# A change to a kernel

A Trainium2 kernel in Tile for eight cores. Each change is traced through the code before it is run; then its result is given, and at the end why.

## The inputs

From the reference program:

~~~python
kernel_name = 'mk_seq_postln_d1_jaxref_r8_38d937'
~~~

The reference program's inputs, by name, type and shape, before any split over the cores:

~~~text
L0_attn_u: bfloat16 [4, 1024, 128]
L0_attn_W_in: bfloat16 [256, 128]
L0_attn_log_lambda: bfloat16 [256]
L0_attn_W_out: bfloat16 [128, 256]
L0_attn_D: bfloat16 [128]
L0_ffn_ln1_w: bfloat16 [128]
L0_ffn_ln2_w: bfloat16 [128]
L0_ffn_Wq: bfloat16 [128, 128]
L0_ffn_bq: bfloat16 [128]
L0_ffn_Wk: bfloat16 [128, 32]
L0_ffn_bk: bfloat16 [32]
L0_ffn_Wv: bfloat16 [128, 32]
L0_ffn_bv: bfloat16 [32]
L0_ffn_qn_w: bfloat16 [8]
L0_ffn_kn_w: bfloat16 [8]
L0_ffn_Wg: bfloat16 [8, 8]
L0_ffn_bg: bfloat16 [8]
L0_ffn_Wo: bfloat16 [128, 128]
L0_ffn_bo: bfloat16 [128]
L0_ffn_Wr: bfloat16 [128, 8]
L0_ffn_br: bfloat16 [8]
L0_ffn_W1: bfloat16 [8, 128, 512]
L0_ffn_b1: bfloat16 [8, 512]
L0_ffn_W2: bfloat16 [8, 256, 128]
L0_ffn_b2: bfloat16 [8, 128]
~~~

## The kernel

This version passes the check below.

~~~python
import numpy as np
import ml_dtypes
import concourse.bass as bass
from concourse import mybir
BF = mybir.dt.bfloat16
F32 = mybir.dt.float32
I32 = mybir.dt.int32
ACTF = mybir.ActivationFunctionType
ALU = mybir.AluOpType
P = 128
NEG = -1.0e30
FILL = 368
LIM = 60.0
LIM_BITS = int(np.float32((LIM / 8.0 ** 0.5) ** 0.5).view(np.int32))
def input_shard_spec():
    return {"L0_attn_u": (("core_a", "core_b"), None, None)}
def _tables():
    inv_freq = 1.0 / 10000.0 ** (np.arange(0, 8, 2, dtype=np.float64) / 8.0)
    rope = np.zeros((2, P, 4, 2, 3, 8), np.float32)
    p = np.arange(P)
    for par in range(2):
        for c in range(4):
            toks = [256 * c + 2 * p + par]
            for b in range(2):
                toks.append(128 * (2 * c + b) + 2 * (p % 64) + np.where(p < 64, par, 1 - par))
            for h in range(3):
                f = toks[h][:, None] * inv_freq[None, :]
                rope[par, :, c, 0, h, :] = np.concatenate([np.cos(f), np.cos(f)], 1)
                rope[par, :, c, 1, h, :] = np.concatenate([-np.sin(f), np.sin(f)], 1)
    causal = np.zeros((2, P, P), np.float32)
    for par in range(2):
        keys = 2 * (p % 64) + np.where(p < 64, par, 1 - par)
        causal[par] = np.where(keys[None, :] <= 2 * (p[:, None] % 64) + par, 0.0, NEG)
    bdmask = (p[:, None] // 8 == p[None, :] // 8).astype(np.float32)
    rep = (np.arange(8)[:, None] == p[None, :] % 8).astype(np.float32)
    keep = np.where(causal[:, 0:64] == 0.0, 3.0e38, 0.0).transpose(0, 2, 1)
    return rope, causal, keep, bdmask, rep
def kernel(tc, ins, outs):
    nc = tc.nc
    bf = ml_dtypes.bfloat16
    rope_np, causal_np, keep_np, bd_np, rep_np = _tables()
    rk_np = np.concatenate([rope_np.reshape(2, P, 192), causal_np, keep_np], 2)
    rope_d = nc.inline_tensor(rk_np.astype(bf), "rope_c")
    bd_d = nc.inline_tensor(bd_np.astype(bf), "bd_c")
    rep_d = nc.inline_tensor(rep_np.astype(bf), "rep_c")
    u, W_in, ll, W_out, D = (ins["L0_attn_" + n] for n in ("u", "W_in", "log_lambda", "W_out", "D"))
    (ln1_w, ln2_w, Wq, bq, Wk, bk, Wv, bv, qn_w, kn_w, Wg, bg, Wo, bo, Wr, br, W1, b1, W2, b2) = (
        ins["L0_ffn_" + n]
        for n in "ln1_w ln2_w Wq bq Wk bk Wv bv qn_w kn_w Wg bg Wo bo Wr br W1 b1 W2 b2".split()
    )
    out = outs[0]
    E_ = mybir.EngineType
    V, S, G, T = nc.vector, nc.scalar, nc.gpsimd, nc.tensor
    def col(ap):
        return ap[:].unsqueeze(1)
    def row(ap, n=P):
        return ap[:].partition_broadcast(n)
    with (
        tc.sbuf_pool(name="const", bufs=1) as cp,
        tc.sbuf_pool(name="work", bufs=2) as wp,
        tc.sbuf_pool(name="pt", bufs=4) as pp,
        tc.psum_pool(name="ps_s", bufs=2) as ps_s,
        tc.psum_pool(name="ps_a", bufs=1) as ps_a,
        tc.psum_pool(name="ps_m", bufs=3) as ps_m,
    ):
        def mm(o, l, r, start=True, stop=True, **k):
            return T.matmul(o, l, r, start=start, stop=stop, skip_group_check=True, **k)
        def psm(shape, dt=F32):
            return ps_m.tile(shape, dt, name="psm", tag="psm")
        def ct(shape, dt, name):
            return cp.tile(shape, dt, name=name)
        u_nat = ct([P, 8, P], BF, "u_nat")
        uv = u[0].rearrange("(b p) d -> p b d", p=P)
        win_nat = ct([P, 2, P], BF, "win_nat")
        wout_nat = ct([P, P, 2], BF, "wout_nat")
        llt = ct([P, 2], BF, "llt")
        Dt = ct([P, 1], BF, "Dt")
        l1 = ct([P, 2], BF, "l1")
        wqkv_n = ct([P, 192], BF, "wqkv_n")
        bqkv = ct([P, 192], BF, "bqkv")
        wqk = ct([P, 2, 8], BF, "wqk")
        rk = ct([P, 384], BF, "rk")
        sm8 = ct([8, 12], BF, "sm8")
        eyeb = ct([P, P], BF, "eyeb")
        eye = ct([P, P], F32, "eye")
        onec = ct([P, 1], BF, "onec")
        epsc = ct([P, 3], F32, "epsc")
        qpd = ct([P, 4, 4, 128], BF, "qpd")
        kpd = ct([P, 8, 128], BF, "kpd")
        vaug = ct([P, 8, 4, 9], BF, "vaug")
        lam = ct([P, 2], F32, "lam")
        oml = ct([P, 2], F32, "oml")
        el = ct([P, 2], F32, "el")
        winT = ct([P, 256], BF, "winT")
        uT = ct([P, 4, 2, 64, 2], BF, "uT")
        xs = [ct([P, 4, 2, 64, 2], BF, f"xs{h}") for h in range(2)]
        KT = ct([P, 8, 4, P], BF, "KT")
        Q4 = ct([P, 4, 4, P], BF, "Q4")
        x1b = ct([P, 4, P], F32, "x1b")
        x1s = ct([P, 4, P], F32, "x1s")
        rope = ct([P, 4, 2, 24, 8], BF, "rope")
        w8 = ct([P, 8], F32, "w8")
        woc = ct([P, 2, P], BF, "woc")
        wot = ct([P, 2, P], F32, "wot")
        wom = ct([P, 2], F32, "wom")
        Df = ct([P, 2], F32, "Df")
        dc = ct([P, P], BF, "dc")
        l1f = ct([P, 2], F32, "l1f")
        wqkv = ct([P, 192], BF, "wqkv")
        rep = ct([8, P], BF, "rep")
        bdm = ct([P, P], BF, "bdm")
        bo_b = ct([P, P], BF, "bo_b")
        wo_n = ct([P, P], BF, "wo_n")
        wr_n = ct([P, 8], BF, "wr_n")
        br_b = ct([P, 8], BF, "br_b")
        w1 = ct([P, 8, 512], BF, "w1")
        w2 = ct([P, 8, 2, P], BF, "w2")
        b1p = ct([16, 512], BF, "b1p")
        b2p = ct([16, P], BF, "b2p")
        wmax = ct([1, 1], F32, "wmax")
        run = ct([P, 9], F32, "run")
        tri = ct([P, 2, P], F32, "tri")
        smax = ct([P, 4, 16], F32, "smax")
        wz = ct([P, 512], BF, "wz")
        wgr = ct([8, 16, 8], BF, "wgr")
        wgbd = ct([P, P], BF, "wgbd")
        bgn = ct([P, 1], F32, "bgn")
        wrf = ct([P, 8], F32, "wrf")
        gather = [ct([P, 8, P], BF, f"gather{c}") for c in range(4)]
        mine = [ct([P, P], BF, f"mine{c}") for c in range(4)]
        rkv = rk[:, 0:192].rearrange("p (c t h d) -> p c t h d", c=4, t=2, h=3)
        kpv = kpd[:].rearrange("p b (g r) -> p b g r", g=4)
        qpv = qpd[:].rearrange("p c j (g r) -> p c (j g) r", g=4)
        spar = nc.gpsimd.partition_id() % 2
        tpar = nc.tensor.partition_id() % 2
        tpar = nc.tensor.snap(tpar)
        toth = nc.tensor.snap(1 - tpar)
        def half(t, c, sel):
            return t[:, c, :, :, bass.ds(sel, 1)]
        def loads():
            D_ = nc.sync.dma_start
            D_(out=u_nat[:, 0:2, :], in_=uv[:, 0:2, :])
            nc.scalar.dma_start(out=wqk[:, 1, :], in_=row(kn_w))
            D_(out=wqk[:, 0, :], in_=row(qn_w))
            nc.scalar.dma_start(out=llt[:], in_=ll[:].rearrange("(p h) -> p h", h=2))
            D_(out=win_nat[:], in_=W_in[:, :].rearrange("(p h) d -> p h d", h=2))
            S.preload_act_table_set("natural_log_exp_and_others")
            D_(out=wout_nat[:], in_=W_out[:, :].rearrange("d (p h) -> d p h", h=2))
            nc.gpsimd.dma_start(
                out=rk[:], in_=rope_d[bass.ds(spar, 1), :, :].rearrange("o p a -> (o p) a"),
            )
            G.memset(qpd[:, 2:4], 0.0)
            D_(out=Dt[:], in_=col(D))
            D_(out=u_nat[:, 2:4, :], in_=uv[:, 2:4, :])
            D_(out=wqkv_n[:, 0:128], in_=Wq[:, :])
            D_(out=wqkv_n[:, 128:160], in_=Wk[:, :])
            D_(out=wqkv_n[:, 160:192], in_=Wv[:, :])
            D_(out=l1[:, 0:1], in_=col(ln1_w))
            D_(out=u_nat[:, 4:6, :], in_=uv[:, 4:6, :])
            D_(out=bqkv[:, 0:128], in_=row(bq))
            D_(out=bqkv[:, 128:160], in_=row(bk))
            D_(out=bqkv[:, 160:192], in_=row(bv))
            D_(out=u_nat[:, 6:8, :], in_=uv[:, 6:8, :])
            D_(out=sm8[:, 2:3], in_=col(bg))
            D_(out=sm8[:, 3:11], in_=Wg[:, :])
            D_(out=rep[:], in_=rep_d[:, :])
            D_(out=bdm[:], in_=bd_d[:, :])
            D_(out=l1[:, 1:2], in_=col(ln2_w))
            D_(out=bo_b[:], in_=row(bo))
            D_(out=wo_n[:], in_=Wo[:, :])
            D_(out=wr_n[:], in_=Wr[:, :])
            D_(out=br_b[:], in_=row(br))
            D_(out=w1[:], in_=W1[:, :, :].rearrange("e d f -> d e f"))
            D_(out=w2[:], in_=W2[:, :, :].rearrange("e (h f) d -> f e h d", h=2))
            D_(out=b1p[0:8, :], in_=b1[:, :])
            D_(out=b2p[8:16, :], in_=b2[:, :])
        def expand_rope(c):
            for t in range(2):
                wr_ = wp.tile([P, 1, 8], F32, name="wr_")
                G.tensor_tensor(wr_[:, 0, :], rkv[:, c, t, 0, :], w8[:], ALU.mult)
                G.tensor_copy(rope[:, c, t, 0:16, :], wr_[:].to_broadcast([P, 16, 8]))
            for t in range(2):
                G.tensor_copy(
                    rope[:, c, t, 16:24, :].rearrange("p (b g) d -> p b g d", b=2),
                    rkv[:, c, t, 1:3, :].unsqueeze(2).to_broadcast([P, 2, 4, 8]),
                )
        heads = {}
        def head_in(c):
            pt = psm([P, 1024], BF)
            for b in range(2):
                T.transpose(pt[:, 128 * b : 128 * b + 128], u_nat[:, 2 * c + b, :], eyeb[:])
            S.activation(uT[:, c].rearrange("p a b c -> p (a b c)"), pt[:, 0:256], ACTF.Copy)
        def head_proj(c):
            heads[c] = up = ps_s.tile([P, 2, 256], F32, name="hd", tag="sps")
            for h in range(2):
                mm(up[:, h, :], winT[:, 128 * h : 128 * h + 128], uT[:, c].rearrange("p a b c -> p (a b c)"))
        def head_out(c):
            up = cp.tile([P, 2, 256], F32, name=f"up{c}")
            S.activation(up[:], heads[c][:], ACTF.Copy)
            heads[c] = up
        def scan(c, h):
            up = heads[c]
            init = 0.0 if c == 0 else xs[h][:, c - 1, 1, 63, 1:2]
            V.tensor_tensor_scan(
                xs[h][:, c].rearrange("p a b c -> p (a b c)"),
                lam[:, h : h + 1].to_broadcast([P, 256]),
                up[:, h, :], init, ALU.mult, ALU.add,
            )
        def prep(c, lite=False):
            yield 0
            zc = psm([P, 512])
            zcv = zc[:, 0:256].rearrange("p (b s i) -> p b s i", b=2, s=2)
            sels = ((0, tpar), (1, toth))
            for s_, sel in sels:
                mm(zcv[:, :, s_, :], dc[:], half(uT, c, sel), start=(s_ == 0), stop=False)
                mm(zcv[:, :, s_, :], eyeb[:], half(uT, c, sel), start=False, stop=False)
            for h in range(2):
                for s_, sel in sels:
                    mm(zcv[:, :, s_, :], woc[:, h, :], half(xs[h], c, sel), start=False, stop=(h == 1))
            yield 1
            z32 = wp.tile([P, 2, 2, 64], F32, name="z32")
            zv = z32[:].rearrange("p a b c -> p (a b c)")
            if c < 2:
                S.activation(zv, zc[:, 0:256], ACTF.Copy)
            else:
                V.tensor_copy(zv, zc[:, 0:256])
            yield 0
            zof = wp.tile([P, 2, 64], F32, name="zof")
            zcb = wp.tile([P, 3, 2, 64], BF, name="zcb")
            zcv2 = zcb[:].rearrange("p k b i -> p k (b i)")
            zsq = wp.tile([P, 3, 2, 64], BF, name="zsq")
            zsv = zsq[:].rearrange("p k b i -> p k (b i)")
            V.tensor_copy(zcb[:, 0:2].rearrange("p k b i -> p (k b i)"), zv)
            if c < 2:
                S.activation(zsq[:, 0:2].rearrange("p k b i -> p (k b i)"), zv, ACTF.Square)
            else:
                V.tensor_tensor(zsq[:, 0:2].rearrange("p k b i -> p (k b i)"), zv, zv, ALU.mult)
            V.tensor_copy(zcb[:, 2], zcb[:, 0:2, 0, :])
            V.tensor_copy(zsq[:, 2], zsq[:, 0:2, 0, :])
            G.tensor_copy(zof[:], z32[:, :, 0, :])
            yield 1
            qk = zc
            st = zc[:, 256:259]
            zo = zc[:, 260:388]
            for b in range(2):
                mm(st[:, b : b + 1], zsv[:, b], onec[:])
            for b in range(2):
                o = qk[:, 128:256].rearrange("p (t b n) -> p b t n", t=2, b=2)[:, b]
                mm(o, zcv2[:, b], wqkv[:, 128:192].rearrange("p (t n) -> p t n", t=2))
            mm(qk[:, 0:128], zcv2[:, 2], wqkv[:, 0:128])
            mm(st[:, 2:3], zsv[:, 2], onec[:])
            if c >= 2 and not lite:
                T.transpose(zo, zof[:].rearrange("p b i -> p (b i)"), eye[:])
            yield 1
            vv = wp.tile([P, 4], F32, name="vv")
            S.activation(vv[:, 0:3], st, ACTF.Ln, scale=1.0 + 1e-6, bias=epsc[:, 0:1])
            av = wp.tile([P, 4], F32, name="av")
            S.activation(av[:, 0:3], vv[:, 0:3], ACTF.Exp, scale=-0.5)
            S.activation(vv[:, 3:4], st[:, 2:3], ACTF.Ln, bias=epsc[:, 1:2])
            S.activation(av[:, 3:4], vv[:, 3:4], ACTF.Exp, scale=-0.5)
            yield 1
            yield 2
            X = wp.tile([P, 192], BF, name="X")
            V.scalar_tensor_tensor(X[:, 0:128], qk[:, 0:128], av[:, 2:3], bqkv[:, 0:128], ALU.mult, ALU.add)
            for b in range(2):
                V.scalar_tensor_tensor(
                    X[:, 128 + 32 * b : 160 + 32 * b], qk[:, 128 + 32 * b : 160 + 32 * b], av[:, b : b + 1],
                    bqkv[:, 128:160], ALU.mult, ALU.add,
                )
            sq = wp.tile([P, 192], BF, name="sq")
            V.tensor_tensor(sq[:], X[:], X[:], ALU.mult)
            t1 = wp.tile([P, 192], BF, name="t1")
            V.tensor_tensor(t1[:], X[:], rope[:, c, 0].rearrange("p h d -> p (h d)"), ALU.mult)
            ss = wp.tile([P, 24], F32, name="ss")
            V.tensor_reduce(ss[:], sq[:].rearrange("p (h d) -> p h d", d=8), mybir.AxisListType.X, ALU.add)
            for b in range(2):
                V.scalar_tensor_tensor(
                    vaug[:, 2 * c + b, :, 0:8],
                    qk[:, 192 + 32 * b : 224 + 32 * b].rearrange("p (g d) -> p g d", d=8), av[:, b : b + 1],
                    bqkv[:, 160:192].rearrange("p (g d) -> p g d", d=8), ALU.mult, ALU.add,
                )
            yield 1
            if c < 2 and not lite:
                T.transpose(zo, zof[:].rearrange("p b i -> p (b i)"), eye[:])
            t2 = wp.tile([P, 192], BF, name="t2")
            t2v = t2[:].rearrange("p (h a d) -> p h a d", a=2, d=4)
            Xv = X[:].rearrange("p (h a d) -> p h a d", a=2, d=4)
            rv = rope[:, c, 1].rearrange("p h (a d) -> p h a d", a=2)
            for a in range(2):
                V.tensor_tensor(t2v[:, :, a, :], Xv[:, :, 1 - a, :], rv[:, :, a, :], ALU.mult)
            V.tensor_tensor(t1[:], t1[:], t2[:], ALU.add)
            yield 1
            yield 2
            S.activation(ss[:], ss[:], ACTF.Ln, scale=1.0 / 8, bias=epsc[:, 2:3])
            rr = wp.tile([P, 24], F32, name="rr")
            S.activation(rr[:], ss[:], ACTF.Exp, scale=-0.5)
            yield 1
            yield 2
            V.tensor_tensor(
                kpv[:, 2 * c : 2 * c + 2, :, 0:8],
                t1[:, 128:192].rearrange("p (b g d) -> p b g d", b=2, d=8),
                rr[:, 16:24].rearrange("p (b g) -> p b g", b=2).unsqueeze(3).to_broadcast([P, 2, 4, 8]),
                ALU.mult,
            )
            V.tensor_tensor(
                qpd[:, c].rearrange("p j (g r) -> p j g r", g=4)[:, :, :, 0:8],
                t1[:, 0:128].rearrange("p (g j d) -> p j g d", j=4, d=8),
                rr[:, 0:16].rearrange("p (g j) -> p j g", j=4).unsqueeze(3).to_broadcast([P, 4, 4, 8]),
                ALU.mult,
            )
            if c and not lite:
                V.tensor_scalar(x1s[:, c, :], zo, av[:, 3:4], None, ALU.mult)
            yield 1
            tk = psm([P, 1024], BF)
            if c == 0:
                tq = ps_s.tile([P, 2, 512], F32, name="tq", tag="sps")[:, 0, :].bitcast(BF)
            elif c == 1:
                tq = psm([P, 1024], BF)
            else:
                tq = tk[:, 256:768]
            for b in range(2):
                T.transpose(tk[:, 128 * b : 128 * b + 128], kpd[:, 2 * c + b, :], eyeb[:])
            for j in range(4):
                T.transpose(tq[:, 128 * j : 128 * j + 128], qpd[:, c, j, :], eyeb[:])
            yield 1
            def keys(g):
                r = slice(32 * g, 32 * g + 32)
                o, i = KT[r, 2 * c : 2 * c + 2, g, :], tk[r, 0:256].rearrange("p (b k) -> p b k", b=2)
                if c == 0 and g < 2:
                    S.activation(o, i, ACTF.Copy)
                else:
                    V.tensor_copy(o, i)
            keys(0)
            keys(1)
            if c == 1:
                S.activation(Q4[:, c].rearrange("p j q -> p (j q)"), tq[:, 0:512], ACTF.Copy)
            else:
                V.tensor_copy(Q4[:, c].rearrange("p j q -> p (j q)"), tq[:, 0:512])
            keys(2)
            keys(3)
            if c == 0 and not lite:
                V.tensor_scalar(x1s[:, c, :], zo, av[:, 3:4], None, ALU.mult)
            yield 1
        units = [(c, kb, gp) for c in range(4) for kb in range(2 * c + 2) for gp in range(2)]
        accs, prs, Os, spss = {}, {}, {}, {}
        busy = []
        def late(i):
            c, kb, gp = units[i]
            return kb >= 2 * c and (0 < c < 3)
        def score(i):
            c, kb, gp = units[i]
            q0 = 64 if kb == 2 * c + 1 else 0
            sps = spss[i] = ps_s.tile([P, 2, 4, P], F32, name="sps", tag="sps")
            for gi in range(2):
                mm(sps[:, gi, :, q0:128], KT[:, kb, 2 * gp + gi, :], Q4[:, c, :, q0:128], stop=kb < 2 * c or late(i))
                if kb >= 2 * c and not late(i):
                    mm(sps[:, gi, :, q0 : q0 + 64], rk[:, 192:320],
                       eyeb[:, 0:64].unsqueeze(1).to_broadcast([P, 4, 64]), start=False)
        def score_bound():
            V.tensor_reduce(wmax[:], wqk[0:1].rearrange("p a b -> p (a b)"), mybir.AxisListType.X, ALU.max,
                            apply_absolute_value=True)
        def big_scores():
            v = nc.values_load(wmax[:].bitcast(I32), engines=[E_.PE, E_.Activation, E_.DVE, E_.Pool])
            return v > LIM_BITS
        def row_max(c):
            for j in range(4):
                for b in range(c + 1):
                    t = ps_s.tile([P, 2, 4, P], F32, name="smx", tag="sps")
                    for k in range(2):
                        mm(t[:, k], Q4[:, c, j, :], KT[:, 2 * b + k, :, :])
                    if b == c:
                        V.tensor_tensor(t[:], t[:], tri[:].unsqueeze(2).to_broadcast([P, 2, 4, P]), ALU.add)
                    V.tensor_reduce(
                        smax[:, b, 4 * j : 4 * j + 4], t[:].rearrange("p b g k -> p g b k"), mybir.AxisListType.XY, ALU.max,
                    )
            V.tensor_reduce(
                qpv[:, c, :, 8], smax[:, 0 : c + 1, :].rearrange("p b h -> p h b"), mybir.AxisListType.X, ALU.max, negate=True,
            )
        def expo(i):
            c, kb, gp = units[i]
            q0 = 64 if kb == 2 * c + 1 else 0
            sps = spss.pop(i)
            pr = prs[i] = pp.tile([P, 2, 4, P], BF, name="pr")
            S.activation(
                pr[:].rearrange("p a j q -> p (a j) q")[:, :, q0:128],
                sps[:].rearrange("p a j q -> p (a j) q")[:, :, q0:128],
                ACTF.Exp,
            )
            if late(i):
                dq = pr[:].rearrange("p a j q -> p (a j) q")[:, :, q0 : q0 + 64]
                G.tensor_tensor(dq.bitcast(mybir.dt.int16), dq.bitcast(mybir.dt.int16),
                                rk[:, 320:384].bitcast(mybir.dt.int16).unsqueeze(1).to_broadcast([P, 8, 64]), ALU.min)
        def fill(c, k=1):
            for _ in range(k):
                mm(accs[c][:, 144 : 144 + FILL], eyeb[:], wz[:, 0:FILL], start=False, stop=False)
        def weigh(i):
            c, kb, gp = units[i]
            q0 = 64 if kb == 2 * c + 1 else 0
            pr = prs.pop(i)
            if c not in accs:
                accs[c] = ps_a.tile([P, 512], F32, name="acc", tag="acc")
            acc = accs[c][:, 0:144].rearrange("p (h d) -> p h d", d=9)
            last = kb == 2 * c + 1
            for gi in range(2):
                g = 2 * gp + gi
                for j in range(4):
                    mm(
                        acc[q0:128, 4 * g + j, :], pr[:, gi, j, q0:128], vaug[:, kb, g, :],
                        start=(kb == 0 and g == 0 and j == 0), stop=last,
                    )
            if busy:
                busy.clear()
            elif not (last and (gp == 1 or c == 3)):
                fill(c)
            if last and gp == 1:
                rden = wp.tile([P, 16], F32, name="rden")
                V.reciprocal(rden[:], acc[:, :, 8])
                O = Os[c] = wp.tile([P, 16, 8], BF, name="O")
                V.tensor_tensor(O[:], acc[:, :, 0:8], rden[:].unsqueeze(2).to_broadcast([P, 16, 8]), ALU.mult)
        def post(c):
            O = Os.pop(c)
            tail = c == 3
            def idle(k):
                if tail:
                    fill(3, k)
            pa = psm([P, 512])
            oT_ = pa[:, 0:64].bitcast(BF)
            T.transpose(oT_, O[:].rearrange("p h d -> p (h d)"), eyeb[:])
            G.tensor_tensor(x1b[:, c, :], x1s[:, c, :], bo_b[:], ALU.add)
            yield 1
            OT = wp.tile([P, P], BF, name="OT")
            V.tensor_copy(OT[:], oT_)
            yield 1
            gp_ = pa[:, 128:256]
            mm(gp_, wgbd[:], OT[:])
            xT = ps_s.tile([P, 512], F32, name="xT", tag="sps")[:, 0:128] if tail else pa[:, 0:128]
            if tail:
                mm(xT, x1b[:, c, :], eye[:], start=True, stop=False)
            idle(5)
            yield 1
            tg = wp.tile([P, P], F32, name="tg")
            S.activation(tg[:], gp_, ACTF.Exp, bias=bgn[:], scale=-1.0)
            yield 0 if tail else 1
            S.activation(tg[:], tg[:], ACTF.Ln, bias=1.0)
            yield 0
            S.activation(tg[:], tg[:], ACTF.Exp, scale=-1.0)
            yield 1
            if tail:
                yield 2
            og = wp.tile([P, P], BF, name="og")
            V.tensor_tensor(og[:], tg[:], OT[:], ALU.mult)
            yield 1
            if not tail:
                mm(xT, x1b[:, c, :], eye[:], start=True, stop=False)
            mm(xT, wo_n[:], og[:], start=False, stop=True)
            ao = pa[:, 256:384]
            mm(ao, og[:], wo_n[:])
            idle(2)
            yield 1
            xTf = wp.tile([P, P], F32, name="xTf")
            S.activation(xTf[:], xT, ACTF.Copy)
            x2 = wp.tile([P, P], F32, name="x2")
            V.tensor_tensor(x2[:], ao, x1b[:, c, :], ALU.add)
            junk = wp.tile([P, P], F32, name="junk")
            ms = wp.tile([P, 1], F32, name="ms")
            V.tensor_tensor_reduce(
                out=junk[:], in0=x2[:], in1=x2[:], op0=ALU.mult, op1=ALU.add, scale=1.0 / P, scalar=1e-6,
                accum_out=ms[:],
            )
            yield 1
            yield 2
            xTb = wp.tile([P, P], BF, name="xTb")
            V.tensor_scalar(xTb[:], xTf[:], l1f[:, 1:2], None, ALU.mult)
            lg = pa[:, 384:392]
            mm(lg, xTf[:], wrf[:])
            idle(5)
            r2 = wp.tile([P, 1], F32, name="r2")
            lm = wp.tile([P, 1], F32, name="lm")
            s2 = wp.tile([P, 1], F32, name="s2")
            S.activation(lm[:], ms[:], ACTF.Ln)
            S.activation(r2[:], lm[:], ACTF.Exp, scale=-0.5)
            S.activation(s2[:], lm[:], ACTF.Exp, scale=0.5)
            x12 = wp.tile([P, P], F32, name="x12")
            G.tensor_tensor(x12[:], x1s[:, c, :], x2[:], ALU.add)
            yield 1
            yield 2
            lgs = wp.tile([P, 8], F32, name="lgs")
            V.scalar_tensor_tensor(lgs[:], lg, r2[:], br_b[:], ALU.mult, ALU.add)
            V.tensor_tensor_scan(run[:, 1:9], lgs[:], lgs[:], run[:, 0:1], ALU.max, ALU.max)
            top = wp.tile([P, 2, 9], F32, name="top")
            V.tensor_scalar(top[:, 1, :], run[:], run[:, 8:9], r2[:], ALU.is_ge, ALU.mult)
            V.tensor_scalar(top[:, 0, :], run[:], run[:, 8:9], None, ALU.is_ge)
            oh = wp.tile([P, 16], BF, name="oh")
            V.tensor_tensor(oh[:].rearrange("p (a e) -> p a e", a=2), top[:, :, 1:9], top[:, :, 0:8], ALU.subtract)
            yield 1
            mk = wp.tile([P, 8, P], BF, name="mk")
            hm = wp.tile([P, 8, P], BF, name="hm")
            mb = [None, None]
            def mask(i):
                t = ps_s.tile([P, 2, 4, P], F32, name="mbs", tag="sps")[:, 0] if tail else psm([P, 4, P])[:]
                mb[i] = t
                for e in range(4):
                    k = 8 + 4 * i + e
                    mm(mb[i][:, e, :], oh[:, k : k + 1].to_broadcast([P, P]), eyeb[:])
            def mask_out(i):
                if i == 0 or tail:
                    S.activation(mk[:, 4 * i : 4 * i + 4, :], mb[i], ACTF.Copy)
                else:
                    V.tensor_copy(mk[:, 4 * i : 4 * i + 4, :], mb[i])
            def mask_in(i):
                for e in ((0, 2), (2, 4)) if tail and i == 0 else ((0, 4),):
                    r = slice(4 * i + e[0], 4 * i + e[1])
                    V.tensor_tensor(
                        hm[:, r, :], mb[i][:, e[0] : e[1], :] if tail else mk[:, r, :],
                        xTb[:].unsqueeze(1).to_broadcast([P, e[1] - e[0], P]), ALU.mult,
                    )
            yield 2
            yield 2
            mask(0)
            oT = pa[:, 400:464].bitcast(BF)
            if tail:
                mask(1)
            T.transpose(oT[0:16, :], oh[:], eyeb[:])
            ohT = wp.tile([16, P], BF, name="ohT")
            if tail:
                yield 0
                mask_in(0)
                mask_in(1)
                mask_out(0)
                mask_out(1)
                V.tensor_copy(ohT[:], oT[0:16, :])
            else:
                yield 1
                mask_out(0)
                V.tensor_copy(ohT[:], oT[0:16, :])
                yield 1
                mask(1)
                yield 1
                mask_in(0)
                mask_out(1)
                mask_in(1)
            yield 1
            uu = psm([P, 4, P])
            def up_(e):
                busy.append(0)
                for f in range(4):
                    mm(uu[:, f, :], w1[:, e, 128 * f : 128 * f + 128], hm[:, e, :],
                       start=(e == 0 and f == 0), stop=False)
            for e in range(8):
                up_(e)
                if e < 7:
                    yield 1
            for f in (2, 3, 0, 1):
                mm(uu[:, f, :], b1p[:, 128 * f : 128 * f + 128], ohT[:], start=False, stop=True)
            yy = pa[:, 0:128]
            mm(yy, ohT[:], b2p[:], start=True, stop=False)
            yield 0
            idle(6)
            yield 1
            tt = wp.tile([P, 2, P], F32, name="tt")
            parts = (0, 1) if tail else (slice(0, 2),)
            for h in parts:
                S.activation(tt[:, h], uu[:, 2:4][:, h], ACTF.Exp, scale=-1.0)
            yield 0
            for h in parts:
                S.activation(tt[:, h], tt[:, h], ACTF.Ln, bias=1.0)
            yield 0
            for h in parts:
                S.activation(tt[:, h], tt[:, h], ACTF.Exp, scale=-1.0)
            yield 1
            yield 2
            yield 2
            act = wp.tile([P, 2, P], BF, name="act")
            if not tail:
                V.tensor_tensor(act[:], tt[:], uu[:, 0:2, :], ALU.mult)
            else:
                V.tensor_tensor(act[:, 0], tt[:, 0], uu[:, 0, :], ALU.mult)
            yield 0
            am = wp.tile([P, 2, 8, P], BF, name="am")
            def am_(h, a=0, b=8):
                V.tensor_tensor(
                    am[:, h, a:b], mk[:, a:b], act[:, h, :].unsqueeze(1).to_broadcast([P, b - a, P]), ALU.mult
                )
            def down(h):
                busy.append(0)
                for e in range(8):
                    mm(yy, am[:, h, e, :], w2[:, e, h, :], start=False, stop=(h == 1 and e == 7))
            if c < 2:
                am_(0)
                yield 1
                yield 2
                am_(1)
                down(0)
                yield 1
                yield 2
            else:
                am_(0, 0, 4)
                yield 0
                am_(0, 4, 8)
                yield 0
                if tail:
                    V.tensor_tensor(act[:, 1], tt[:, 1], uu[:, 1, :], ALU.mult)
                am_(1, 0, 4)
                if not tail:
                    yield 0
                    down(0)
                    yield 0
                am_(1, 4, 8)
                yield 0
                if tail:
                    down(0)
            down(1)
            yield 1
            yield 2
            z2 = wp.tile([P, P], F32, name="z2")
            V.scalar_tensor_tensor(z2[:], yy, s2[:], x12[:], ALU.mult, ALU.add)
            yield 0
            bs = wp.tile([P, 6], F32, name="bs")
            V.bn_stats(bs[:], z2[:])
            yield 0
            mv = wp.tile([P, 2], F32, name="mv")
            V.bn_aggr(mv[:], bs[:])
            yield 1
            yield 2
            rf = wp.tile([P, 1], F32, name="rf")
            S.activation(rf[:], mv[:, 1:2], ACTF.Ln, bias=epsc[:, 1:2])
            S.activation(rf[:], rf[:], ACTF.Exp, scale=-0.5)
            if c == 2:
                nm = wp.tile([P, 2], F32, name="nm")
                G.tensor_scalar(nm[:, 0:1], mv[:, 0:1], -1.0, None, ALU.mult)
                S.activation(nm[:, 1:2], nm[:, 0:1], ACTF.Copy, scale=rf[:])
                S.activation(mine[c][:], z2[:], ACTF.Identity, scale=rf[:], bias=nm[:, 1:2])
            else:
                yield 1
                yield 2
                V.tensor_scalar(mine[c][:], z2[:], mv[:, 0:1], rf[:], ALU.subtract, ALU.mult)
            send(c)
        ov = out[:, :, :].rearrange("b (c p s) d -> c p b (s d)", c=4, s=2)
        def send(c):
            with tc.collective(replica_groups=[list(range(8))], shared_outs=[gather[c][:]], sems=1) as cc:
                (recv,) = cc.sems
                inc = cc.remote_dma_broadcast_einops(gather[c][:], mine[c][:], remote_sem=recv, repeat="R p f -> S p R f")
                cc.wait_inc(recv, inc, acquire=[gather[c][:]])
            nc.sync.dma_start(out=ov[c], in_=gather[c][:].rearrange("p (b s) d -> p b (s d)", s=2))
        def late_weights():
            V.tensor_copy(wgr[:], sm8[:, 3:11].unsqueeze(1).to_broadcast([8, 16, 8]))
            V.tensor_copy(l1f[:, 1:2], l1[:, 1:2])
            V.tensor_scalar(wrf[:], wr_n[:], l1f[:, 1:2], None, ALU.mult)
            yield
            pt = psm([P, 512])
            mm(pt[:, 0:128], rep[:], wgr[:].rearrange("p a b -> p (a b)"))
            mm(pt[:, 128:129], rep[:], sm8[:, 2:3])
            yield
            V.tensor_tensor(wgbd[:], pt[:, 0:128], bdm[:], ALU.mult)
            V.tensor_scalar(bgn[:], pt[:, 128:129], -1.0, None, ALU.mult)
            yield
        def warm(k):
            t = psm([P, 512])
            for _ in range(k):
                mm(t[:], eyeb[:], wz[:])
        def step(g, n=1):
            for _ in range(n):
                while next(g, 1) == 2:
                    pass
        def advance(g):
            while next(g, 1) == 0:
                pass
        def first():
            pt = psm([P, 1024], BF)
            for h in range(2):
                T.transpose(pt[:, 128 * h : 128 * h + 128], win_nat[:, h, :], eyeb[:])
            V.tensor_copy(winT[:], pt[:, 0:256])
            S.activation(el[:], llt[:], ACTF.Exp, scale=-1.0)
            S.activation(
                KT[:, 0:4].rearrange("p b g k -> p b (g k)"), wz[:].unsqueeze(1).to_broadcast([P, 4, 512]), ACTF.Copy,
            )
            V.tensor_scalar_add(el[:], el[:], 1.0)
            V.reciprocal(lam[:], el[:])
            V.tensor_scalar(oml[:], lam[:], -1.0, 1.0, ALU.mult, ALU.add)
            head_proj(0)
            pt = psm([P, 1024], BF)
            for h in range(2):
                T.transpose(pt[:, 128 * h : 128 * h + 128], wout_nat[:, :, h], eyeb[:])
            for h in range(2):
                S.activation(wot[:, h, :], pt[:, 128 * h : 128 * h + 128], ACTF.Copy, scale=oml[:, h : h + 1],
                             accum_out=wom[:, h : h + 1])
            scan(0, 0)
            V.tensor_copy(Df[:, 0:1], Dt[:])
            V.tensor_scalar(Df[:, 1:2], Dt[:], 1.0 / P, 1.0 / P, ALU.mult, ALU.add)
            V.tensor_scalar(dc[:], eye[:], Df[:, 0:1], Df[:, 1:2], ALU.mult, ALU.subtract)
            scan(0, 1)
            V.tensor_scalar(wom[:], wom[:], 1.0 / P, None, ALU.mult)
            for h in range(2):
                V.tensor_scalar(woc[:, h, :], wot[:, h, :], wom[:, h : h + 1], None, ALU.subtract)
        def ones():
            G.memset(kpv[:, :, :, 8], 1.0)
            G.memset(vaug[:, :, :, 8], 1.0)
        def w8_():
            G.tensor_tensor(w8[:], wqk[:, 0, :], wqk[:, 1, :], ALU.mult)
            G.tensor_scalar(w8[:], w8[:], 8.0 ** -0.5, None, ALU.mult)
        def wqkv_():
            V.tensor_copy(l1f[:, 0:1], l1[:, 0:1])
            V.tensor_scalar(wqkv[:], wqkv_n[:], l1f[:, 0:1], None, ALU.mult)
        def take_max():
            first()
            ones()
            w8_()
            wqkv_()
            G.memset(KT[:, 4:8], 0.0)
            G.memset(tri[:], 0.0)
            G.memset(tri[0:64, 1, :], NEG)
            for b in range(2):
                r = slice(64 * b, 64 * b + 64)
                G.tensor_copy(tri[r, b, :], rk[r, 192:320])
            for c in range(4):
                if c:
                    head_in(c)
                    head_proj(c)
                    for h in range(2):
                        scan(c, h)
                expand_rope(c)
                for _ in prep(c, lite=True):
                    pass
                row_max(c)
        with tc.manual_schedule(engines={E_.PE, E_.Activation, E_.DVE, E_.Pool}):
            W = (2, 1, 2, 2, 2)
            V.memset(eyeb[:], 0.0)
            G.affine_select(eyeb[:], eyeb[:], pattern=[[-1, P]], compare_op=ALU.not_equal, fill=1.0, base=0,
                            channel_multiplier=1)
            V.memset(onec[:], 1.0 / P)
            for k, e in enumerate((1e-11, 1e-5, 1e-6)):
                V.memset(epsc[:, k : k + 1], e)
            V.memset(run[:, 0:1], -3.0e38)
            V.memset(wz[:], 0.0)
            V.memset(b1p[:], 0.0)
            V.memset(b2p[:], 0.0)
            loads()
            V.tensor_copy(eye[:], eyeb[:])
            V.memset(kpd[:], 0.0)
            V.memset(qpd[:, 0:2], 0.0)
            score_bound()
            head_in(0)
            big = big_scores()
            with tc.If(big):
                take_max()
            first()
            head_in(1)
            warm(2)
            head_proj(1)
            ones()
            w8_()
            expand_rope(0)
            pr_ = [prep(c) for c in range(4)]
            p0, p1 = pr_[0], pr_[1]
            head_in(2)
            step(p0, 2)
            wqkv_()
            scan(1, 0)
            step(p0, 2)
            head_proj(2)
            expand_rope(1)
            step(p0)
            head_out(2)
            step(p0)
            scan(1, 1)
            head_in(3)
            step(p1, 3)
            scan(2, 0)
            step(p0)
            step(p1)
            head_proj(3)
            step(p0, 2)
            step(p1, 2)
            step(p0)
            step(p0)
            step(p0)
            head_out(3)
            G.memset(KT[:, 4:8], 0.0)
            expand_rope(2)
            expand_rope(3)
            n = len(units)
            lw = late_weights()
            gens = [(3, pr_[2]), (6, pr_[3])]
            scans = {0: (2, 1), 2: (3, 0), 3: (3, 1)}
            begin = {0: 6, 1: 14, 2: 26}
            score(0)
            for i in range(n):
                c = units[i][0]
                short = c in (1, 2) and units[i][1] == 2 * c + 1
                live = [g for t, g in gens if i >= t]
                if i >= n - 2:
                    live = []
                expo(i)
                if i + 1 < n:
                    if units[i + 1][0] != c:
                        step(pr_[c + 1], 40)
                    score(i + 1)
                if i < 4:
                    step(p1, 2)
                for g in live:
                    advance(g)
                if i >= 2:
                    weigh(i - 2)
                    k = units[i - 2][0]
                    if k != units[i - 1][0]:
                        gens.append((begin[k], post(k)))
                if i < 4:
                    step(p1)
                if i in scans:
                    scan(*scans[i])
                if 3 <= i < 6:
                    next(lw)
                for g in () if short else live:
                    advance(g)
            weigh(n - 2)
            weigh(n - 1)
            p2, p3 = gens[-1][1], post(3)
            for q, k in (
                (p2, 1), (p3, 1), (p2, 2), (p3, 2),
                (p3, 1), (p2, 1), (p3, 1), (p2, 1), (p3, 1), (p2, 1),
                (p3, 1), (p2, 1), (p3, 3), (p2, 1), (p3, 1),
                (p2, 2), (p3, 1), (p2, 1), (p3, 1), (p2, 1), (p3, 8), (p2, 1),
                (p3, 4), (p2, 2), (p3, 1), (p2, 2), (p3, 20),
            ):
                step(q, k)
~~~

## The check

Each version is built for the chip and then run in the instruction-level simulator with its race detector on. The run must end, and the outputs must be finite and agree with the reference within bounds. A version can fail by a data race, a semaphore race, a deadlock, NaN or inf, wrong values, a read of memory that it has not written, or a refusal by the build. The simulator fills memory that was never written with NaN and refuses most reads of bytes that still belong to an earlier tile. Tile gives a tile its slot at its first write; tiles of one tag take their slots in the order in which the code first writes them, while other ready work may be reordered; a deadlock over slots is found when the kernel is built. The race detector takes semaphore waits and drains, with what follows from them, as order. Queue order serves between TensorE's matmuls and transposes, except in the row-tile case below; on another engine it does not order a compute instruction's write after an earlier compute instruction's read, whatever the distance. It also counts as data races, when nothing orders them, two engines on one PSUM bank and 32-partition quadrant, reads included; two matmuls from different row tiles of one tiling mode into one bank and quadrant; and two Pool instructions in which different Q7 cores both read or both write the same 16 partitions, the cores being counted from each operand's start partition. A wait on an engine's compute instruction covers its earlier compute instructions. Most reads of SBUF or PSUM bytes last written under another tensor's name are refused, padding included.

## Change 1, to the kernel above

~~~diff
--- before.py
+++ after.py
@@ -346,7 +346,7 @@
         busy = []
         def late(i):
             c, kb, gp = units[i]
-            return kb >= 2 * c and (0 < c < 3)
+            return kb >= 2 * c > 0 and (c < 3 or (kb, gp) == (6, 0))
         def score(i):
             c, kb, gp = units[i]
             q0 = 64 if kb == 2 * c + 1 else 0
@@ -780,7 +780,7 @@
             expand_rope(3)
             n = len(units)
             lw = late_weights()
-            gens = [(3, pr_[2]), (6, pr_[3])]
+            gens = [(3, pr_[2]), (7, pr_[3])]
             scans = {0: (2, 1), 2: (3, 0), 3: (3, 1)}
             begin = {0: 6, 1: 14, 2: 26}
             score(0)
@@ -797,7 +797,7 @@
                     score(i + 1)
                 if i < 4:
                     step(p1, 2)
-                for g in live:
+                for g in () if short else live:
                     advance(g)
                 if i >= 2:
                     weigh(i - 2)
@@ -810,7 +810,7 @@
                     scan(*scans[i])
                 if 3 <= i < 6:
                     next(lw)
-                for g in () if short else live:
+                for g in live:
                     advance(g)
             weigh(n - 2)
             weigh(n - 1)
~~~

### Trace

1. The diff, hunk by hunk.
 - `late(i)`: for c=1,2 the condition `kb >= 2 * c` stays; c=0 is still excluded; unit (3,6,0) becomes late. It touches `score`'s `stop` and mask matmul (tag `sps`), and `expo`'s Pool `min` on `pr`.
 - `gens`: `prep(3)` becomes live at i=7 instead of 6 (tag `psm`, `wp` tags).
 - First and second `advance` loops swap the `short` condition. In short iterations the one advance now follows `weigh(i - 2)`.

2. Which units change? c=0 occupies i=0..3, c=1 4..11, c=2 12..23, c=3 24..39. For c=0, `kb >= 2 * c > 0` contains 0>0, False. Unit 36 is (3,6,0), late; 37 (6,1), 38 and 39 (kb=7) keep the matmul mask. Both `score` and `expo` ask the same `late`, so no unit is masked twice or left unmasked.

3. Does unit 36 close its PSUM group? `stop=kb < 2 * c or late(i)` gives stop=True on the sole matmul of each gi, with start=True. Each gi is one 2 KiB bank (4*128 fp32). All columns are written, q0=0.

4. Is the Pool mask right at c=3? `dq` is `pr` columns 0..63; `rk[:, 320:384]` holds `keep` by key partition and the first 64 queries. It depends on parity and block offset, not on c. Queries 64..127 belong to the second block and see all of kb=6. Kept entries meet 3.0e38 as a positive int16 pattern, masked ones meet 0. Exponentials are nonnegative, so int16 order matches; values under 2^24 are exact even in fp32. Even an overflowed inf (0x7F80) at a masked key becomes 0. Both operands are SBUF, legal for Pool; `rk` is loaded in `loads()`.

5. Who orders exp, min and weigh? `S.activation(pr)` precedes the Pool access to the same tile, and `weigh(36)` comes at i=38, after both in code; Tile tracks these accesses. All partitions start at 0, so each Q7 core stays on its own 16. `pr` has four slots and at most three are live.

6. Does `prep(3)` finish in time? Short iterations are 10, 11, 22, 23. Its advances: i=7: 1,2; 8: 3,4; 9: 5,6; 10: 7; 11: 8; 12: 9,10; 13: 11,12; 14: 13,14. `score(24)` is issued at i=23, after `step(pr_[3], 40)`. `scan(3,1)` ran at i=3. Its inputs and `KT` blocks 6,7 are ready.

7. Could the three `psm` slots now lock up? `prep(2)` runs i=3..9: zc2 until i=8 first pass, tk2 from i=8 second pass to i=9. The `late_weights` tile spans i=4..5. `post(0)` takes pa0 at i=6; zc3 comes at i=7. That gives zc2, pa0, zc3: three. At i=8 tk2 replaces zc2. At i=13 tk3 replaces zc3. At i=14, first pass, order is prep3 (tk3's last reads), post0 advance 15 (`mask(0)`), post1 (pa1): three live. This tightest place closes because prep3 stands first in `gens`.

8. Later: post0 and post1 counts. Each short iteration still gives one advance, so post0 reaches 14 by i=13 and post1 trails by 14, as before. At i=21 post1's advance 15 starts a mask tile while pa0, uu0 and pa1 are live: a fourth. Is that a cycle? The mask matmul waits on `act`'s read of uu0, which is on VectorE in the second pass. It needs only earlier ScalarE and TensorE results, and no VectorE instruction before it needs that mask: post1's `ohT` copy follows `act`. PE stalls, then proceeds. At i=22 uu0 is gone and `mask(1)` fits.

9. Work tags and the single `acc`. prep2 and prep3 are the only holders of the prep tags from i=7, with two slots each. `acc` is first written for the next c after `reciprocal` and `O` read the previous one, both in `weigh`; unaffected.

10. Moved advances and `busy`. At i=23 post0's `down(0)` now follows `weigh(21)`, so that `weigh` fills and `weigh(22)` clears `busy`. `fill(2)` adds zeros from `wz` to columns 144..511 of the live `acc`; `acc` columns 0..143 are untouched. The O rows that `post` reads are formed in `weigh` before `gens.append`.

11. Ending list: no short iteration has c=3, and post2 still runs i=26..37 with 24 advances, so the final `step` list meets the same generator positions. `send` order is 0, 1, 2, 3 on every core.

12. Nothing found fails. The riskiest new access is the Pool `min` on `pr` of unit 36, closed by `if late(i)` matching `score`'s dropped mask and by `weigh` two iterations later; next is the slot count at i=14, closed by gens order. The forecast is a pass.

Verdict before the run: it passes the check (chance of passing: 92 in 100).

### Result

The version passed the check.

## Why change 1 passed

A near version deadlocked:

~~~text
concourse.bass_interp.DeadlockException: Deadlock detected!
Tile psm_1411 (needed by I-1412, InstMatmult from kernel.py::67) is waiting for a slot of tag 'psm' (without tag= or offset=, a tile's tag is its name) of pool 'ps_m' (bufs=3); all of that tag's slots are held by psm_1150, psm_1259, psm_1386.
If the tiles on a line above must be live at the same time, raise bufs= for their tag or give some of them another tag.
Core 0, ins I-1413, InstMatmult from kernel.py::67 deadlocked waiting for instruction I-1412, InstMatmult from kernel.py::67 to start in instruction I-1413
[cut]
~~~

From that version to this one:

~~~diff
--- before.py
+++ after.py
@@ -347,5 +347,5 @@
         def late(i):
             c, kb, gp = units[i]
-            return kb >= 2 * c and (0 < c < 3)
+            return kb >= 2 * c > 0 and (c < 3 or (kb, gp) == (6, 0))
         def score(i):
             c, kb, gp = units[i]
@@ -781,5 +781,5 @@
             n = len(units)
             lw = late_weights()
-            gens = [(3, pr_[2]), (10, pr_[3])]
+            gens = [(3, pr_[2]), (7, pr_[3])]
             scans = {0: (2, 1), 2: (3, 0), 3: (3, 1)}
             begin = {0: 6, 1: 14, 2: 26}
~~~

The closest place is the three-slot tag `psm`. `zc` of `prep(3)` stays live until `V.tensor_scalar(x1s[:, c, :], zo, ...)`, reached in its eleventh advance.

With `(10, pr_[3])` that advance falls at i=16, because the short iterations 10 and 11 give one advance each. At i=15 `post(0)` first writes `mask(1)` while its own `pa`, that `zc` and `post(1)`'s `pa` hold all three slots. This fits the message: `psm_1411`, a matmul's tile, waits on `psm_1150`, `psm_1259` and `psm_1386`; the match of names to tiles is likely, as the message prints only numbers. In the same iteration's second pass `mask_out(1)` is a `V.tensor_copy` of that mask. It stands on VectorE ahead of the `x1s` line that would free `zc`, and under `manual_schedule` the queue keeps code order: a cycle.

With `(7, pr_[3])` the `x1s` read comes at i=13, `tk` takes a slot there, and its last reads are in advance 13 at i=14. At i=15 only the two `pa` tiles are held, so `mask(1)` finds a slot. The rule comes from the message and the slot rule given under The check: a first write waits for a free slot of its tag. The `late` edit is consistent between `score` and `expo` and does not touch `psm`.

The trace in hindsight. Steps 6 and 7 decided it: the recounted advances put tk3 at i=13 and its reads at i=14, so zc3 is gone before `post(0)` needs its second mask. Step 7 is false in "This tightest place" for i=14, where three slots suffice: at i=21 a fourth tile is wanted, as step 8 itself finds, and waits for `act`'s read of uu0. Step 12 repeats the slip when it ranks the slot count at i=14 next in risk and leaves out i=21. The trace never looked at `mask(1)` at i=15, where the near version likely stopped, but its count of zc3's life covers it. The result settles the stall at i=21 as no deadlock, and the Pool `min` on unit 36 as sound in the simulator. Chip behaviour: not run.

To carry over. When a generator's start is moved among others sharing a tag, recount in which iteration its tile's last read falls, and check that neither that read nor any instruction queued before it on its engine needs the tile waiting for the slot or work queued behind that tile's first write.
